# A change to a kernel

A Trainium2 kernel in raw Bass. Each change is traced through the code before it is run; then its result is given, and at the end why.

## The inputs

The reference program's inputs, by name, type and shape:

~~~text
x: float32 [128, 64, 384]
adj: float32 [128, 64, 64]
L0_gnn_Wq: float32 [384, 384]
L0_gnn_bq: float32 [384]
L0_gnn_Wk: float32 [384, 384]
L0_gnn_bk: float32 [384]
L0_gnn_Wv: float32 [384, 384]
L0_gnn_bv: float32 [384]
L0_gnn_beta: float32 []
L1_gnn_Wl: float32 [2, 384, 384]
L1_gnn_bl: float32 [2, 384]
L1_gnn_Ws: float32 [2, 384, 384]
L1_gnn_bs: float32 [2, 384]
L1_gnn_Wr: float32 [2, 384, 384]
L1_gnn_br: float32 [2, 384]
L1_gnn_ln_w: float32 [2, 384]
L1_gnn_ln_b: float32 [2, 384]
~~~

## The kernel

This version passes the check below. Parts that the changes do not touch are left out, as marked.

~~~python
from contextlib import ExitStack
import concourse.bass as bass
from concourse import mybir
ALU = mybir.AluOpType
ACT = mybir.ActivationFunctionType
F32 = mybir.dt.float32
F32R = mybir.dt.float32r
F16 = mybir.dt.float16
AX_X = mybir.AxisListType.X
P = 128
N = 64
G = P // N
T = 2
UN = T * P
UG = T * G
D = 384
C = D // P
H = 12
HD = D // H
HC = H // C
PAIRS = H // 2
BP = PAIRS // 2
VC = HD + 1
BANK = 512
LN_EPS = (1e-5, 1e-5, 1e-12, 1e-12)
MASKED = -9000000000000000.0
WQ, WK, WV = 0, 1, 2
def wround(r, which):
    return 3 + 3 * r + which
FILLS = (
    [("QK", k) for k in range(3)] + [("TE", 0), ("TE", 1)]
    + [("TF", 0), ("TF", 1), ("V", 0), ("V", 1), ("UE", 0), ("UF", 0)] + [("S", k) for k in range(4)]
    + [("DF", k) for k in range(3)] + [("AF", 0)] + [("DF", k) for k in range(3, 6)]
    + [("P", k) for k in range(4)] + [("TA", 0), ("TA", 1)]
    + [("DE", k) for k in range(3)] + [("CF", 0), ("CF", 1), ("AE", 0)] + [("DE", k) for k in range(3, 6)]
    + [("O", 0), ("O", 1), ("CE", 0), ("CE", 1)]
)
PER = {}
for _g, _k in FILLS:
    PER[_g] = PER.get(_g, 0) + 1
LAG = {"QK": 0, "V": 0, "S": 0, "P": 0, "O": 0, "TA": -1,
       "TE": 1, "UE": 1, "DE": 1, "AE": 1, "CE": 1,
       "TF": 2, "UF": 2, "DF": 2, "AF": 2, "CF": 2}
def banks():
    out, n = {}, 0
    for fill in FILLS:
        if fill[0] == "AF":
            out[fill] = (n + 4) % 8
        else:
            out[fill] = n % 8
            n += 1
    return out
BANK_OF = banks()
COUNTS = {
    "x_in": 16, "xres_in": 16, "adj0_in": 32, "adjE_in": 16, "adjF_in": 16,
    "qx_moved": 16 * HC, "x1_aged": 16, "x1_moved": 16, "stored": 16,
    "q_hi": 6, "tA_hi": 2, "tA_full": 2, "tE_hi": 2, "tF_hi": 3, "tF_full": 3, "v_hi": 2,
    "u_hhE": 2, "u_hhF": 2, "expE": 1, "expF": 1, "d_hiE": 4, "d_hiF": 4,
    "a_hiE": 1, "a_hiF": 1, "exp0": 2, "p_hi": 8,
    "q_lo": 6, "tE_lo": 2, "v_lo": 2, "a_loE": 1, "a_loF": 1, "d_fullE": 4, "d_fullF": 4, "hsE": 2, "hsF": 2,
    "u_sumE": 2, "u_sumF": 2, "u_maxE": 1, "u_maxF": 1, "u_subE": 1, "u_subF": 1,
    "esumE": 1, "esumF": 1, "easumE": 1, "easumF": 1, "denE": 1, "denF": 1, "rdenE": 1, "rdenF": 1,
    "attnE": 1, "attnF": 1, "diagE": 1, "diagF": 1,
    "s_t": 1, "madd": 1, "s_sum": 4, "s_max": 2, "p_lo": 8, "osum": 2, "o_ready": 2,
    "c_readyE": 2, "c_readyF": 2, "yg": 2, "yb": 2, "zE": 2, "z0": 2, "z1": 2, "out_ready": 2,
    "stats0": 2, "stats1": 2, "statsE": 2, "statsF": 2,
    "neg_mean0": 1, "neg_mean1": 1, "neg_meanE": 1, "mv0": 2, "mv1": 2, "mvE": 2, "mvF": 2, "ve0": 1, "ve1": 1, "veE": 1, "veF": 1,
    "d_loE": 4, "d_loF": 4, "tF_lo": 3, "tA_lo": 2, "eaE": 1, "eaF": 1, "deE": 1, "deF": 1, "maskedE": 2, "maskedF": 2,
    "shift0": 1, "shift1": 1, "shiftE": 1, "rstd0": 1, "rstd1": 1, "rstdE": 1, "rstdF": 1,
    "xb": 1, "s_sub": 2, "x1": 2,
}
def build(nc, x, adj, weights, cols, rows, biases, beta, out):
    U = x.shape[0] // UG
    ctx = ExitStack()
    with ctx:
        def sb(name, shape, dt=F32):
            return ctx.enter_context(nc.sbuf_tensor(name, shape, dt))
        w_hi = sb("w_hi", [P, 9, C, D], F32R)
        w_lo = sb("w_lo", [P, 9, C, D], F32R)
        param_cols = sb("param_cols", [P, 4, C])
        param_rows = sb("param_rows", [P, 3, D])
        beta_col = sb("beta_col", [P, 1])
        bias_rows = sb("bias_rows", [P, 6, D])
        ident = sb("ident", [P, P])
        eye = sb("eye", [P, N])
        later = sb("later", [P, P])
        earlier = sb("earlier", [P, P])
        half_power = sb("half_power", [P, T])
        x_ln = sb("x_ln", [P, T, D])
        x_res = sb("x_res", [P, T, D])
        adj0 = sb("adj0", [P, UG, N])
        madd = sb("madd", [P, UG, N])
        hT = {s: sb(f"hT_{s}", [P, C, 2, UN], F32R) for s in "AEF"}
        hT_full = sb("hT_full", [P, C, UN])
        q_both = sb("q_both", [P, 2, C, UN], F16)
        q_half = [q_both[:, half, :, :] for half in range(2)]
        k_half = [sb(f"k_{n}", [P, C, UN], F16) for n in ("hi", "lo")]
        qx_both = sb("qx_both", [P, 2 * C * UG, HC, N], F16)
        qx = [qx_both[:, half * C * UG:(half + 1) * C * UG, :, :] for half in range(2)]
        v_half = [sb(f"v_{n}", [P, T, H, VC], F16) for n in ("hi", "lo")]
        s = sb("s", [P, T, PAIRS, P])
        s_max = sb("s_max", [P, T, PAIRS * G])
        px = [sb(f"px_{n}", [P, T, H, G, N], F16) for n in ("hi", "lo")]
        o_rsum = sb("o_rsum", [P, T, H])
        o = hT_full[:, :, :].rearrange("p c n -> p (c n)").rearrange("p (t d) -> p t d", t=T)
        x1_mid = sb("x1_mid", [P, T, D])
        x1_old = sb("x1_old", [P, T, D])
        z1 = sb("z1", [P, T, D])
        adjs = {s_: sb(f"adj_{s_}", [P, T, N]) for s_ in "EF"}
        u_s = {s_: sb(f"u_{s_}", [P, T, N]) for s_ in "EF"}
        u_max = {s_: sb(f"u_max_{s_}", [P, T]) for s_ in "EF"}
        ea = {s_: sb(f"ea_{s_}", [P, T, N]) for s_ in "EF"}
        esum = {s_: sb(f"esum_{s_}", [P, T]) for s_ in "EF"}
        easum = {s_: sb(f"easum_{s_}", [P, T]) for s_ in "EF"}
        den = {s_: sb(f"den_{s_}", [P, T]) for s_ in "EF"}
        rden = {s_: sb(f"rden_{s_}", [P, T]) for s_ in "EF"}
        diag = {s_: sb(f"diag_{s_}", [P, T]) for s_ in "EF"}
        attn = {s_: sb(f"attn_{s_}", [P, T, G, N]) for s_ in "EF"}
        a_half = sb("a_half", [P, 2, T, P], F32R)
        a_masked = sb("a_masked", [P, 2, 2, T, P], F32R)
        d_half = sb("d_half", [P, T, 2, 2, D], F32R)
        d_full = sb("d_full", [P, 2, D])
        c_s = {s_: sb(f"c_{s_}", [P, T, D]) for s_ in "EF"}
        stats = {s_: sb(f"stats_{s_}", [P, T, 6]) for s_ in "01EF"}
        mv = {s_: sb(f"mv_{s_}", [P, T, 2]) for s_ in "01EF"}
        ve = {s_: sb(f"ve_{s_}", [P, T]) for s_ in "01EF"}
        rstd = {s_: sb(f"rstd_{s_}", [P, T]) for s_ in "01EF"}
        neg_mean = {s_: sb(f"neg_mean_{s_}", [P, T]) for s_ in "01E"}
        shift = {s_: sb(f"shift_{s_}", [P, T]) for s_ in "01E"}
        def chunks_of(*bufs):
            return [b[:, k * D:(k + 1) * D] for b in bufs for k in range(b.shape[1] // D)]
        early = chunks_of(px[0][:, :, :, :, :].rearrange("p t h g q -> p (t h g q)").bitcast(F32)[:, 0:C * D],
                          px[1][:, :, :, :, :].rearrange("p t h g q -> p (t h g q)").bitcast(F32)[:, 0:C * D],
                          qx[0].rearrange("p a b c -> p (a b c)").bitcast(F32)[:, 0:C * D])
        late = chunks_of(*(b[:, :, :].rearrange("p t d -> p (t d)") for b in (c_s["E"], c_s["F"], x1_old, x1_mid, z1)))
        w_landing = [early[n * C:(n + 1) * C] for n in range(3)] + 2 * [late[n * C:(n + 1) * C] for n in range(3)]
        bank = [ctx.enter_context(nc.psum_tensor(f"bank{b}", [P, BANK], F32)) for b in range(8)]
        sem = {n: ctx.enter_context(nc.semaphore(n)) for n in COUNTS}
        filled = {g: ctx.enter_context(nc.semaphore(f"filled_{g}")) for g in PER}
        const_in = ctx.enter_context(nc.semaphore("const_in"))
        w_in = [ctx.enter_context(nc.semaphore(f"w_in{n}")) for n in range(9)]
        bias_in = ctx.enter_context(nc.semaphore("bias_in"))
        w_hi_done = ctx.enter_context(nc.semaphore("w_hi_done"))
        w_lo_done = ctx.enter_context(nc.semaphore("w_lo_done"))
        pool_const = ctx.enter_context(nc.semaphore("pool_const"))
        zeroed = ctx.enter_context(nc.semaphore("zeroed"))
        dve_const = ctx.enter_context(nc.semaphore("dve_const"))
        def live(u):
            return not isinstance(u, int) or 0 <= u < U
        def is_first(u):
            return isinstance(u, int) and u == 0
        def due(name, u, k=None):
            return u * COUNTS[name] + (COUNTS[name] if k is None else k)
        def nth(g, u, k):
            return u * PER[g] + k + 1
        def ps(g, k):
            return bank[BANK_OF[g, k]]
        def wait_bank(pe, i, g, k):
            at = FILLS.index((g, k))
            mine = BANK_OF[g, k]
            earlier_fills = [(f, 0) for f in reversed(FILLS[:at])]
            for back in (1, 2, 3):
                earlier_fills += [(f, back) for f in reversed(FILLS)]
            for (pg, pk), back in earlier_fills:
                u = i - back - LAG[pg]
                if BANK_OF[pg, pk] == mine and live(u):
                    name, k_read = last_read(pg, pk)
                    pe.wait_ge(sem[name], due(name, u, k_read))
                    return
        def last_read(g, k):
            return {
                "QK": ("q_lo", 2 * k + 2), "V": ("v_lo", k + 1), "S": ("s_sum", k + 1),
                "P": ("p_lo", 2 * k + 2), "O": ("o_ready", k + 1), "TF": ("tF_hi", 2 + k),
                "TE": ("tE_lo", k + 1), "TA": ("tA_hi", k + 1),
                "U" + g[1:]: ("u_sum" + g[1:], 2), "A" + g[1:]: ("a_lo" + g[1:], 1),
                "D" + g[1:]: ("hs" + g[1:], k // 3 + 1) if k % 3 == 1 else ("d_full" + g[1:], 2 * (k // 3) + (k % 3) // 2 + 1),
                "C" + g[1:]: ("c_ready" + g[1:], k + 1),
            }[g]
        block = ctx.enter_context(nc.Block())
        SPECIAL_FIRST = range(-1, 3)
        LOOP = (3, U - 2)
        SPECIAL_LAST = range(U - 2, U + 3)
        def iterations(eng, body):
            for i in SPECIAL_FIRST:
                body(i)
            with eng.Fori(*LOOP) as i:
                body(i)
            for i in SPECIAL_LAST:
                body(i)
        @block.sync
        def _(sp):
            def x_rows(u):
                return x.rearrange("b n d -> (b n) d")[bass.ds(u * UN, UN), :].rearrange("(t p) d -> p t d", p=P)
            def adj_rows(u):
                return adj.rearrange("b i j -> (b i) j")[bass.ds(u * UN, UN), :].rearrange("(t p) j -> p t j", p=P)
            def load_adj0(u):
                src = adj[bass.ds(u * UG, UG), :, :].rearrange("g q k -> q g k")
                for h in range(2):
                    sp.dma_start(adj0[h * N:(h + 1) * N, :, :], src).then_inc(sem["adj0_in"], 16)
            sp.dma_start(x_ln[:, :, :], x_rows(0)).then_inc(sem["x_in"], 16)
            def load_weight(n):
                for c in range(C):
                    sp.dma_start(w_landing[n][c], weights[n, c * P:(c + 1) * P, :]).then_inc(w_in[n], 16)
# ... lines 204 to 215 left out
            def body(i):
# ... lines 217 to 236 left out
                                 .rearrange("(t p) d -> p t d", p=P), c_s["F"][:, :, :]).then_inc(sem["stored"], 16)
# ... lines 238 to 249 left out
                if live(i - 1):
                    if live(i - 2):
                        sp.wait_ge(sem["eaF"], due("eaF", i - 2))
                    sp.dma_start(adjs["F"][:, :, :], adj_rows(i - 1)).then_inc(sem["adjF_in"], 16)
                if live(i):
                    if live(i - 1):
                        sp.wait_ge(sem["eaE"], due("eaE", i - 1))
                    sp.dma_start(adjs["E"][:, :, :], adj_rows(i)).then_inc(sem["adjE_in"], 16)
                if live(i + 1) and live(i):
# ... lines 259 to 266 left out
        def _(pe):
            def transposes(i, g, stage_, src, u):
                for b, chunks in enumerate(((0, 1), (2,))):
                    wait_bank(pe, i, g, b)
                    for c in chunks:
                        for t in range(T):
                            col = (c - chunks[0]) * UN + t * P
                            last = nc.tensor.transpose(ps(g, b)[:, col:col + P], src[:, t, c * P:(c + 1) * P], ident[:, :])
                    last.then_inc(filled[g], 1)
            def project(out_ap, w, m, h_, node0, nodes, finish=None):
                n = 0
                for c in range(C):
                    for wh, hh in ((w_lo, 0), (w_hi, 1), (w_hi, 0)):
                        last = nc.tensor.matmul(out_ap, wh[:, w, c, m * P:(m + 1) * P], h_[:, c, hh, node0:node0 + nodes],
                                                start=(n == 0), stop=(n == 3 * C - 1))
                        n += 1
                return last
            def dense(out_ap, w, h_, t):
                n = 0
                for c in range(C):
                    for hh, wh in ((1, w_hi), (0, w_lo), (0, w_hi)):
                        last = nc.tensor.matmul(out_ap, h_[:, c, hh, t * P:(t + 1) * P], wh[:, w, c, :],
                                                start=(n == 0), stop=(n == 3 * C - 1))
                        n += 1
                return last
            def similarity(i, g, stage_):
                wait_bank(pe, i, g, 0)
                h_ = hT[stage_]
                for t in range(T):
                    tile = slice(t * P, (t + 1) * P)
                    both = ps(g, 0)[:, t * 2 * P:(t + 1) * 2 * P]
                    cross = ps(g, 0)[:, t * 2 * P + P:(t + 1) * 2 * P]
                    for c in range(C):
                        nc.tensor.matmul(both, h_[:, c, 0, tile], h_[:, c, :, tile], start=(c == 0), stop=False)
                        last = nc.tensor.matmul(cross, h_[:, c, 1, tile], h_[:, c, 0, tile], start=False, stop=(c == C - 1))
                last.then_inc(filled[g], 1)
            def weigh(i, g, stage_, r, t):
                for which in range(3):
                    wait_bank(pe, i, g, 3 * t + which)
                    dense(ps(g, 3 * t + which)[:, 0:D], wround(r, which), hT[stage_], t)\
                        .then_inc(filled[g], 1)
            def flip_attention(i, g, stage_, u):
                wait_bank(pe, i, g, 0)
                pe.wait_ge(sem["attn" + stage_], due("attn" + stage_, u))
                for t in range(T):
                    last = nc.tensor.transpose(ps(g, 0)[:, t * P:(t + 1) * P],
                                               attn[stage_][:, t, :, :].rearrange("p g j -> p (g j)"), ident[:, :])
                last.then_inc(filled[g], 1)
            def context(i, g, stage_, u):
# ... lines 316 to 339 left out
                                dst = ps("S", 2 * t + b)[:, (pp * G + g) * N:(pp * G + g + 1) * N]
# ... lines 341 to 345 left out
            def flip_probabilities(i, u):
                for t in range(T):
                    pe.wait_ge(sem["exp0"], due("exp0", u, t + 1))
                    for b in range(2):
                        wait_bank(pe, i, "P", 2 * t + b)
                        for pp in range(BP):
                            last = nc.tensor.transpose(ps("P", 2 * t + b)[:, pp * P:(pp + 1) * P],
                                                       s[:, t, BP * b + pp, :], ident[:, :])
                        last.then_inc(filled["P"], 1)
            def attend(i, u):
                pe.wait_ge(sem["v_lo"], due("v_lo", u))
                for t in range(T):
                    wait_bank(pe, i, "O", t)
                    pe.wait_ge(sem["p_lo"], due("p_lo", u, 4 * (t + 1)))
                    for h in range(H):
                        for n, (ph, vh) in enumerate(((1, 0), (0, 1), (0, 0))):
                            last = nc.tensor.matmul(ps("O", t)[:, h * VC:(h + 1) * VC],
                                                    px[ph][:, t, h, :, :].rearrange("p g q -> p (g q)"),
                                                    v_half[vh][:, t, h, :], start=(n == 0), stop=(n == 2))
                    last.then_inc(filled["O"], 1)
            def body(i):
                u0, uE, uF = i, i - 1, i - 2
                if live(u0):
                    if is_first(u0):
                        pe.wait_ge(w_lo_done, 3 * C)
                    pe.wait_ge(sem["tA_lo"], due("tA_lo", u0))
                    for b in range(3):
                        wait_bank(pe, i, "QK", b)
# ... lines 374 to 391 left out
                if live(uF):
                    pe.wait_ge(sem["tF_lo"], due("tF_lo", uF))
                    pe.wait_ge(sem["tF_hi"], due("tF_hi", uF))
                    similarity(i, "UF", "F")
# ... lines 396 to 423 left out
        def _(act):
            def split_weights(which):
                for n in which:
                    act.wait_ge(w_in[n], 16 * C)
                    for c in range(C):
                        nc.scalar.copy(w_hi[:, n, c, :], w_landing[n][c]).then_inc(w_hi_done, 1)
            split_weights(range(2))
            def norm_apply(which, u, dst, src, name):
                act.wait_ge(sem["shift" + which], due("shift" + which, u))
                act.wait_ge(sem["rstd" + which], due("rstd" + which, u))
                for t in range(T):
                    nc.scalar.activation(dst[:, t, :], src[:, t, :], ACT.Identity, bias=shift[which][:, t:t + 1],
                                         scale=rstd[which][:, t:t + 1]).then_inc(sem[name], 1)
            def relu_hi(g, stage_, u, hi_name):
                for b, chunks in enumerate(((0, 1), (2,))):
                    act.wait_ge(filled[g], nth(g, u, b))
                    nc.scalar.activation(hT[stage_][:, chunks[0]:chunks[-1] + 1, 0, :],
                                         ps(g, b)[:, 0:len(chunks) * UN].rearrange("p (c n) -> p c n", n=UN),
                                         ACT.Relu).then_inc(sem[hi_name], 1)
            def weigh_hi(stage_, u, t):
                if stage_ == "E" and live(u - 1):
                    act.wait_ge(filled["CF"], nth("CF", u - 1, t))
                for side in range(2):
                    act.wait_ge(sem["d_full" + stage_], due("d_full" + stage_, u, 2 * t + side + 1))
                    nc.scalar.copy(d_half[:, t, side, 0, :], d_full[:, side, :])\
                        .then_inc(sem["d_hi" + stage_], 1)
            def similarity_hi(g, stage_, u):
                act.wait_ge(filled[g], nth(g, u, 0))
                v = ps(g, 0)[:, :].rearrange("p (t x j) -> p t x j", t=T, x=2)
                for gr in range(G):
                    own = slice(gr * N, (gr + 1) * N)
                    nc.scalar.copy(u_s[stage_][own, :, :], v[own, :, 0, own]).then_inc(sem["u_hh" + stage_], 1)
            def similarity_exp(stage_, u):
                act.wait_ge(sem["u_sub" + stage_], due("u_sub" + stage_, u))
                nc.scalar.activation(u_s[stage_][:, :, :], u_s[stage_][:, :, :], ACT.Exp, scale=float(D) ** -0.5)\
                    .then_inc(sem["exp" + stage_], 1)
            def flip_hi(g, stage_, u):
                act.wait_ge(filled[g], nth(g, u, 0))
                nc.scalar.copy(a_half[:, 0, :, :], ps(g, 0)[:, 0:T * P].rearrange("p (t i) -> p t i", t=T))\
                    .then_inc(sem["a_hi" + stage_], 1)
            def query_key_hi(u, b):
                act.wait_ge(filled["QK"], nth("QK", u, b))
                for part in range(2):
                    m = 2 * b + part
                    dst = (q_half, k_half)[m // C][0]
                    nc.scalar.activation(dst[:, m % C, :], ps("QK", b)[:, part * UN:(part + 1) * UN], ACT.Identity,
                                         bias=param_cols[:, m // C, m % C:m % C + 1]).then_inc(sem["q_hi"], 1)
            def body(i):
# ... lines 472 to 484 left out
                if live(uF):
                    if live(u0 - 1):
                        act.wait_ge(sem["x1"], due("x1", u0 - 1))
                    if live(u0):
                        act.wait_ge(sem["tA_lo"], due("tA_lo", u0))
                    for c in range(C):
                        if c != 1:
# ... lines 492 to 527 left out
                    for n in range(2 * T):
                        act.wait_ge(filled["P"], nth("P", u0, n))
                        t, b = n // 2, n % 2
                        for g in range(G):
                            own = slice(g * N, (g + 1) * N)
                            nc.scalar.copy(px[0][own, t, 2 * BP * b:2 * BP * (b + 1), g, :],
                                           ps("P", n)[own, 0:BP * P].rearrange("p (h q) -> p h q", q=N))\
                                .then_inc(sem["p_hi"], 1)
                if live(i + 1):
                    for b, chunks in enumerate(((0, 1), (2,))):
                        act.wait_ge(filled["TA"], nth("TA", i + 1, b))
                        src = ps("TA", b)[:, 0:len(chunks) * UN].rearrange("p (c n) -> p c n", n=UN)
                        span = slice(chunks[0], chunks[-1] + 1)
                        nc.scalar.activation(hT_full[:, span, :], src, ACT.Relu).then_inc(sem["tA_full"], 1)
                        nc.scalar.activation(hT["A"][:, span, 0, :], src, ACT.Relu).then_inc(sem["tA_hi"], 1)
                if is_first(i + 1):
                    split_weights(range(3, 6))
                    act.wait_ge(const_in, 48)
                if live(uE):
                    weigh_hi("E", uE, 0)
                    flip_hi("AE", "E", uE)
                    weigh_hi("E", uE, 1)
            def exp_scores(u, t):
                act.wait_ge(sem["s_sub"], due("s_sub", u, t + 1))
                nc.scalar.activation(s[:, t, :, :], s[:, t, :, :], ACT.Exp).then_inc(sem["exp0"], 1)
            iterations(act, body)
        @block.gpsimd
        def _(pool):
            nc.gpsimd.memset(ident[:, :], 0.0)
            nc.gpsimd.memset(later[:, :], 0.0)
            nc.gpsimd.memset(half_power[:, :], -0.5)
            nc.gpsimd.memset(earlier[:, :], 0.0).then_inc(pool_const, 1)
            pool.wait_ge(pool_const, 1)
            for g in range(G):
                own = slice(g * N, (g + 1) * N)
                nc.gpsimd.memset(later[own, own], 1.0)
                last = nc.gpsimd.memset(earlier[own, own], 1.0)
            last.then_inc(pool_const, 1)
            pool.wait_ge(pool_const, 2)
            nc.gpsimd.affine_select(out=ident[:, :], in_=ident[:, :], compare_op=ALU.not_equal, fill=1.0,
                                    base=0, pattern=[[-1, P]], channel_multiplier=1)
            nc.gpsimd.affine_select(out=later[:, :], in_=later[:, :], compare_op=ALU.is_gt, fill=0.0,
                                    base=0, pattern=[[-1, P]], channel_multiplier=1)
            nc.gpsimd.affine_select(out=earlier[:, :], in_=earlier[:, :], compare_op=ALU.is_gt, fill=0.0,
                                    base=0, pattern=[[1, P]], channel_multiplier=-1).then_inc(pool_const, 2)
            def zero_fill():
                pool.wait_ge(w_lo_done, 3 * C)
                for half in range(2):
                    nc.gpsimd.memset(qx[half].rearrange("p a b c -> p (a b c)").bitcast(F32), 0.0)
                for half in range(2):
                    last = nc.gpsimd.memset(px[half][:, :, :, :, :].rearrange("p t h g q -> p (t h g q)").bitcast(F32), 0.0)
                last.then_inc(zeroed, 1)
            def inverse_root(which, u):
                pool.wait_ge(sem["ve" + which], due("ve" + which, u))
                nc.gpsimd.tensor_tensor(rstd[which][:, :], ve[which][:, :], half_power[:, :], ALU.pow)\
                    .then_inc(sem["rstd" + which], 1)
                if which != "F":
                    pool.wait_ge(sem["neg_mean" + which], due("neg_mean" + which, u))
                    pool.wait_ge(sem["rstd" + which], due("rstd" + which, u))
                    nc.gpsimd.tensor_tensor(shift[which][:, :], neg_mean[which][:, :], rstd[which][:, :], ALU.mult)\
                        .then_inc(sem["shift" + which], 1)
            def weigh_adjacency(stage_, u):
                pool.wait_ge(sem["adj" + stage_ + "_in"], due("adj" + stage_ + "_in", u))
                pool.wait_ge(sem["exp" + stage_], due("exp" + stage_, u))
                nc.gpsimd.tensor_tensor(ea[stage_][:, :, :], u_s[stage_][:, :, :], adjs[stage_][:, :, :], ALU.mult)\
                    .then_inc(sem["ea" + stage_], 1)
            def diagonal(stage_, u):
                pool.wait_ge(sem["attn" + stage_], due("attn" + stage_, u))
                nc.gpsimd.tensor_tensor(u_s[stage_][:, :, :], attn[stage_][:, :, 0, :],
                                        eye[:, :].unsqueeze(1).to_broadcast([P, T, N]), ALU.mult)\
                    .then_inc(sem["de" + stage_], 1)
            def weigh_lo(stage_, u, t):
                for side in range(2):
                    pool.wait_ge(sem["d_hi" + stage_], due("d_hi" + stage_, u, 2 * t + side + 1))
                    nc.gpsimd.tensor_tensor(d_half[:, t, side, 1, :], d_full[:, side, :], d_half[:, t, side, 0, :].bitcast(F32), ALU.subtract)\
                        .then_inc(sem["d_lo" + stage_], 1)
            def subtract_max(u, t):
                pool.wait_ge(sem["s_max"], due("s_max", u, t + 1))
                rows_of = s[:, t, :, :].rearrange("p a (g k) -> p (a g) k", k=N)
                nc.gpsimd.tensor_tensor(rows_of, rows_of, s_max[:, t, :].unsqueeze(2).to_broadcast([P, PAIRS * G, N]),
                                        ALU.subtract).then_inc(sem["s_sub"], 1)
            def mask(stage_, u):
                pool.wait_ge(sem["a_lo" + stage_], due("a_lo" + stage_, u))
                pool.wait_ge(sem["a_hi" + stage_], due("a_hi" + stage_, u))
                src = a_half[:, :, :, :].rearrange("p x t i -> p (x t) i").bitcast(F32)
                for side, m in enumerate((later, earlier)):
                    nc.gpsimd.tensor_tensor(a_masked[:, side, :, :, :].rearrange("p x t i -> p (x t) i"), src,
                                            m[:, :].unsqueeze(1).to_broadcast([P, 2 * T, P]), ALU.mult)\
                        .then_inc(sem["masked" + stage_], 1)
            def body(i):
                u0, uE, uF = i, i - 1, i - 2
                if live(uF):
                    for c in range(C):
                        pool.wait_ge(sem["tF_hi"], due("tF_hi", uF, c + 1))
                        pool.wait_ge(sem["tF_full"], due("tF_full", uF, c + 1))
                        nc.gpsimd.tensor_tensor(hT["F"][:, c, 1, :], hT_full[:, c, :],
                                                hT["F"][:, c, 0, :].bitcast(F32), ALU.subtract).then_inc(sem["tF_lo"], 1)
                if live(uE):
                    weigh_adjacency("E", uE)
                if live(uF):
                    weigh_adjacency("F", uF)
                if live(u0):
                    subtract_max(u0, 0)
                if live(u0):
                    subtract_max(u0, 1)
                if live(i + 1):
                    inverse_root("0", i + 1)
                if live(uF):
                    weigh_lo("F", uF, 0)
                    mask("F", uF)
                    weigh_lo("F", uF, 1)
                if live(u0):
                    pool.wait_ge(sem["xres_in"], due("xres_in", u0))
                    nc.gpsimd.tensor_tensor(x_res[:, :, :], x_res[:, :, :],
                                            param_rows[:, 0:1, :].to_broadcast([P, T, D]), ALU.add)\
                        .then_inc(sem["xb"], 1)
                if live(uF):
                    diagonal("F", uF)
                if live(uE):
                    diagonal("E", uE)
                if live(i + 1):
                    for b, span in enumerate((slice(0, 2), slice(2, 3))):
                        pool.wait_ge(sem["tA_hi"], due("tA_hi", i + 1, b + 1))
                        pool.wait_ge(sem["tA_full"], due("tA_full", i + 1, b + 1))
                        nc.gpsimd.tensor_tensor(hT["A"][:, span, 1, :], hT_full[:, span, :],
                                                hT["A"][:, span, 0, :].bitcast(F32), ALU.subtract)\
                            .then_inc(sem["tA_lo"], 1)
                if is_first(i + 1):
                    zero_fill()
                    pool.wait_ge(const_in, 48)
                if live(uE):
                    weigh_lo("E", uE, 0)
                    mask("E", uE)
                    weigh_lo("E", uE, 1)
                if live(u0):
                    pool.wait_ge(sem["xb"], due("xb", u0))
                    for t in range(T):
                        pool.wait_ge(sem["o_ready"], due("o_ready", u0, t + 1))
                        nc.gpsimd.tensor_tensor(x_res[:, t, :], o[:, t, :], x_res[:, t, :], ALU.add)\
                            .then_inc(sem["x1"], 1)
                    inverse_root("1", u0)
                if live(uE):
                    inverse_root("E", uE)
                if live(uF):
                    inverse_root("F", uF)
            iterations(pool, body)
        @block.vector
        def _(dve):
            def split_weights(which):
                for n in which:
                    for c in range(C):
                        dve.wait_ge(w_hi_done, C * n + c + 1)
                        nc.vector.tensor_tensor(w_lo[:, n, c, :], w_landing[n][c], w_hi[:, n, c, :].bitcast(F32),
                                                ALU.subtract).then_inc(w_lo_done, 1)
            for half in range(2):
                nc.vector.memset(v_half[half][:, :, :, HD:VC], 1.0 - half)
            dve.wait_ge(pool_const, 4)
            nc.vector.tensor_tensor(eye[:, :], ident[:, 0:N], ident[:, N:P], ALU.add).then_inc(dve_const, 1)
            def norm_stats(which, u, srcs, names):
                eps = LN_EPS["01EF".index(which)]
                for t in range(T):
                    if names:
                        dve.wait_ge(sem[names], due(names, u, None if COUNTS[names] != T else t + 1))
                    nc.vector.bn_stats(stats[which][:, t, :], srcs[:, t, :]).then_inc(sem["stats" + which], 1)
                dve.wait_ge(sem["stats" + which], due("stats" + which, u))
                nc.vector.memset(ve[which][:, :], eps)
                for t in range(T):
                    nc.vector.bn_aggr(mv[which][:, t, :], stats[which][:, t, :]).then_inc(sem["mv" + which], 1)
                dve.wait_ge(sem["mv" + which], due("mv" + which, u))
                nc.vector.tensor_tensor(ve[which][:, :], ve[which][:, :], mv[which][:, :, 1], ALU.add)\
                    .then_inc(sem["ve" + which], 1)
                if which != "F":
                    nc.vector.tensor_scalar(neg_mean[which][:, :], mv[which][:, :, 0], -1.0, None, ALU.mult)\
                        .then_inc(sem["neg_mean" + which], 1)
            def relu_lo(g, stage_, u, hi_name, lo_name):
                for b, chunks in enumerate(((0, 1), (2,))):
                    dve.wait_ge(sem[hi_name], due(hi_name, u, b + 1))
                    span = slice(chunks[0], chunks[-1] + 1)
                    nc.vector.scalar_tensor_tensor(hT[stage_][:, span, 1, :],
                                                   ps(g, b)[:, 0:len(chunks) * UN].rearrange("p (c n) -> p c n", n=UN), 0.0,
                                                   hT[stage_][:, span, 0, :].bitcast(F32), ALU.max, ALU.subtract)\
                        .then_inc(sem[lo_name], 1)
            def similarity_softmax_1(g, stage_, u):
                dve.wait_ge(sem["u_hh" + stage_], due("u_hh" + stage_, u))
                v = ps(g, 0)[:, :].rearrange("p (t x j) -> p t x j", t=T, x=2)
                for gr in range(G):
                    own = slice(gr * N, (gr + 1) * N)
                    nc.vector.tensor_tensor(u_s[stage_][own, :, :], v[own, :, 1, own], u_s[stage_][own, :, :], ALU.add)\
                        .then_inc(sem["u_sum" + stage_], 1)
                dve.wait_ge(sem["u_sum" + stage_], due("u_sum" + stage_, u))
                nc.vector.tensor_reduce(u_max[stage_][:, :], u_s[stage_][:, :, :], AX_X, ALU.max)\
                    .then_inc(sem["u_max" + stage_], 1)
                dve.wait_ge(sem["u_max" + stage_], due("u_max" + stage_, u))
                nc.vector.tensor_tensor(u_s[stage_][:, :, :], u_s[stage_][:, :, :],
                                        u_max[stage_][:, :].unsqueeze(2).to_broadcast([P, T, N]), ALU.subtract)\
                    .then_inc(sem["u_sub" + stage_], 1)
            def similarity_softmax_2(stage_, u):
                dve.wait_ge(sem["exp" + stage_], due("exp" + stage_, u))
                nc.vector.tensor_reduce(esum[stage_][:, :], u_s[stage_][:, :, :], AX_X, ALU.add)\
                    .then_inc(sem["esum" + stage_], 1)
                dve.wait_ge(sem["ea" + stage_], due("ea" + stage_, u))
                nc.vector.tensor_reduce(easum[stage_][:, :], ea[stage_][:, :, :], AX_X, ALU.add)\
                    .then_inc(sem["easum" + stage_], 1)
                dve.wait_ge(sem["esum" + stage_], due("esum" + stage_, u))
                dve.wait_ge(sem["easum" + stage_], due("easum" + stage_, u))
                nc.vector.scalar_tensor_tensor(den[stage_][:, :], esum[stage_][:, :], 1e-10, easum[stage_][:, :],
                                               ALU.mult, ALU.add).then_inc(sem["den" + stage_], 1)
                dve.wait_ge(sem["den" + stage_], due("den" + stage_, u))
                nc.vector.reciprocal(rden[stage_][:, :], den[stage_][:, :]).then_inc(sem["rden" + stage_], 1)
                dve.wait_ge(sem["rden" + stage_], due("rden" + stage_, u))
                nc.vector.tensor_tensor(attn[stage_][:, :, :, :],
                                        ea[stage_][:, :, :].unsqueeze(2).to_broadcast([P, T, G, N]),
                                        rden[stage_][:, :].unsqueeze(2).unsqueeze(3).to_broadcast([P, T, G, N]), ALU.mult)\
                    .then_inc(sem["attn" + stage_], 1)
            def diagonal_sum(stage_, u):
                dve.wait_ge(sem["de" + stage_], due("de" + stage_, u))
                nc.vector.tensor_reduce(diag[stage_][:, :], u_s[stage_][:, :, :], AX_X, ALU.add)\
                    .then_inc(sem["diag" + stage_], 1)
            def weigh_full(g, stage_, r, u, t):
                for which in range(3):
                    dve.wait_ge(filled[g], nth(g, u, 3 * t + which))
                    if which == 1:
                        if stage_ == "F" and live(u - 1):
                            dve.wait_ge(sem["stored"], due("stored", u - 1))
                        dst, name = c_s[stage_][:, t, :], "hs"
                    else:
                        if t == 1:
                            dve.wait_ge(sem["d_lo" + stage_], due("d_lo" + stage_, u, which // 2 + 1))
                        elif stage_ == "E" and live(u - 1):
                            dve.wait_ge(sem["d_loF"], due("d_loF", u - 1, 3 + which // 2))
                        elif stage_ == "F":
                            dve.wait_ge(sem["d_loE"], due("d_loE", u, 3 + which // 2))
                        dst, name = d_full[:, which // 2, :], "d_full"
                    nc.vector.tensor_tensor(dst, ps(g, 3 * t + which)[:, 0:D], bias_rows[:, 3 * r + which, :], ALU.add)\
                        .then_inc(sem[name + stage_], 1)
            def flip_lo(g, stage_, u):
                dve.wait_ge(sem["a_hi" + stage_], due("a_hi" + stage_, u))
                nc.vector.tensor_tensor(a_half[:, 1, :, :], ps(g, 0)[:, 0:T * P].rearrange("p (t i) -> p t i", t=T),
                                        a_half[:, 0, :, :].bitcast(F32), ALU.subtract).then_inc(sem["a_lo" + stage_], 1)
            def add_same(g, stage_, u):
                dve.wait_ge(sem["diag" + stage_], due("diag" + stage_, u))
                dve.wait_ge(sem["hs" + stage_], due("hs" + stage_, u))
                for t in range(T):
                    dve.wait_ge(filled[g], nth(g, u, t))
                    nc.vector.scalar_tensor_tensor(c_s[stage_][:, t, :], c_s[stage_][:, t, :], diag[stage_][:, t:t + 1],
                                                   ps(g, t)[:, 0:D], ALU.mult, ALU.add)\
                        .then_inc(sem["c_ready" + stage_], 1)
            def score_sums(u, t):
                for b in range(2):
                    dve.wait_ge(filled["S"], nth("S", u, 2 * t + b))
                    nc.vector.scalar_tensor_tensor(
                        s[:, t, BP * b:BP * (b + 1), :],
                        ps("S", 2 * t + b)[:, 0:BP * P].rearrange("p (a k) -> p a k", a=BP), float(HD) ** -0.5,
                        madd[:, G * t:G * (t + 1), :].rearrange("p g k -> p (g k)").unsqueeze(1)
                        .to_broadcast([P, BP, P]), ALU.mult, ALU.add).then_inc(sem["s_sum"], 1)
                dve.wait_ge(sem["s_sum"], due("s_sum", u, 2 * (t + 1)))
                nc.vector.tensor_reduce(s_max[:, t, :], s[:, t, :, :].rearrange("p a (g k) -> p (a g) k", k=N),
                                        AX_X, ALU.max).then_inc(sem["s_max"], 1)
            def query_key_lo(u, b):
                dve.wait_ge(sem["q_hi"], due("q_hi", u, 2 * b + 2))
                for part in range(2):
                    m = 2 * b + part
                    half = (q_half, k_half)[m // C]
                    nc.vector.scalar_tensor_tensor(half[1][:, m % C, :], ps("QK", b)[:, part * UN:(part + 1) * UN],
                                                   param_cols[:, m // C, m % C:m % C + 1], half[0][:, m % C, :],
                                                   ALU.add, ALU.subtract).then_inc(sem["q_lo"], 1)
            def body(i):
                u0, uE, uF, uO = i, i - 1, i - 2, i - 3
                if live(u0):
                    query_key_lo(u0, 0)
                    query_key_lo(u0, 1)
                if live(uO):
                    dve.wait_ge(sem["rstdF"], due("rstdF", uO))
                    for t in range(T):
                        nc.vector.scalar_tensor_tensor(c_s["F"][:, t, :], c_s["F"][:, t, :], mv["F"][:, t, 0:1],
                                                       param_rows[:, 1, :], ALU.subtract, ALU.mult)\
                            .then_inc(sem["yg"], 1)
                    for t in range(T):
                        dve.wait_ge(sem["yg"], due("yg", uO, t + 1))
                        nc.vector.scalar_tensor_tensor(c_s["F"][:, t, :], c_s["F"][:, t, :], rstd["F"][:, t:t + 1],
                                                       param_rows[:, 2, :], ALU.mult, ALU.add)\
                            .then_inc(sem["yb"], 1)
                if live(u0):
                    query_key_lo(u0, 2)
                if live(uE):
                    relu_lo("TE", "E", uE, "tE_hi", "tE_lo")
                if live(uO):
                    dve.wait_ge(sem["x1_moved"], due("x1_moved", uO))
                    for t in range(T):
                        dve.wait_ge(sem["yb"], due("yb", uO, t + 1))
                        nc.vector.scalar_tensor_tensor(c_s["F"][:, t, :], c_s["F"][:, t, :], 0.0, x1_old[:, t, :],
                                                       ALU.max, ALU.add).then_inc(sem["out_ready"], 1)
                if live(u0):
                    dve.wait_ge(sem["adj0_in"], due("adj0_in", u0))
                    nc.vector.tensor_scalar(madd[:, :, :], adj0[:, :, :], 0.0, MASKED, ALU.is_le, ALU.mult)\
                        .then_inc(sem["s_t"], 1)
                    for t in range(T):
                        dve.wait_ge(sem["v_hi"], due("v_hi", u0, t + 1))
                        nc.vector.tensor_tensor(v_half[1][:, t, :, 0:HD], ps("V", t)[:, 0:D].rearrange("p (h d) -> p h d", h=H),
                                                v_half[0][:, t, :, 0:HD], ALU.subtract).then_inc(sem["v_lo"], 1)
                    dve.wait_ge(sem["s_t"], due("s_t", u0))
                    nc.vector.scalar_tensor_tensor(madd[:, :, :], adj0[:, :, :], beta_col[:, 0:1], madd[:, :, :],
                                                   ALU.mult, ALU.add).then_inc(sem["madd"], 1)
                if live(uE):
                    similarity_softmax_1("UE", "E", uE)
                if live(uF):
                    similarity_softmax_1("UF", "F", uF)
                if live(u0):
                    dve.wait_ge(sem["madd"], due("madd", u0))
                    score_sums(u0, 0)
                if live(uF):
                    similarity_softmax_2("F", uF)
                if live(u0):
                    score_sums(u0, 1)
                if live(i + 1):
                    norm_stats("0", i + 1, x_ln, "x_in")
                    if is_first(i + 1):
                        split_weights(range(6))
                        dve.wait_ge(const_in, 48)
                if is_first(u0):
                    split_weights(range(6, 9))
                if is_first(uE):
                    dve.wait_ge(bias_in, 16)
                if live(uF):
                    weigh_full("DF", "F", 1, uF, 0)
                    flip_lo("AF", "F", uF)
                if live(uE):
                    similarity_softmax_2("E", uE)
                if live(uF):
                    weigh_full("DF", "F", 1, uF, 1)
                if live(u0):
                    for n in range(2 * T):
                        t, b = n // 2, n % 2
                        dve.wait_ge(sem["p_hi"], due("p_hi", u0, 2 * n + 2))
                        for g in range(G):
                            own = slice(g * N, (g + 1) * N)
                            at = (own, t, slice(2 * BP * b, 2 * BP * (b + 1)), g)
                            nc.vector.tensor_tensor(px[1][at], ps("P", n)[own, 0:BP * P].rearrange("p (h q) -> p h q", q=N),
                                                    px[0][at], ALU.subtract).then_inc(sem["p_lo"], 1)
                if live(uE):
                    diagonal_sum("E", uE)
                    weigh_full("DE", "E", 0, uE, 0)
                if live(uF):
                    diagonal_sum("F", uF)
                    add_same("CF", "F", uF)
                if live(uE):
                    flip_lo("AE", "E", uE)
                if live(uF):
                    norm_stats("F", uF, c_s["F"], "c_readyF")
                if live(uE):
                    weigh_full("DE", "E", 0, uE, 1)
                if live(u0):
                    if live(uF):
                        dve.wait_ge(sem["tF_lo"], due("tF_lo", uF))
                    if live(i + 1):
                        dve.wait_ge(sem["tA_lo"], due("tA_lo", i + 1))
                    for t in range(T):
                        dve.wait_ge(filled["O"], nth("O", u0, t))
                        v = ps("O", t)[:, 0:H * VC].rearrange("p (h c) -> p h c", c=VC)
                        nc.vector.reciprocal(o_rsum[:, t, :], v[:, :, HD]).then_inc(sem["osum"], 1)
                        dve.wait_ge(sem["osum"], due("osum", u0, t + 1))
                        nc.vector.tensor_tensor(o[:, t, :].rearrange("p (h d) -> p h d", h=H), v[:, :, 0:HD],
                                                o_rsum[:, t, :].unsqueeze(2).to_broadcast([P, H, HD]), ALU.mult)\
                            .then_inc(sem["o_ready"], 1)
                if live(uE):
                    add_same("CE", "E", uE)
                if live(u0):
                    norm_stats("1", u0, x_res, "x1")
                if live(uE):
                    norm_stats("E", uE, c_s["E"], "c_readyE")
            iterations(dve, body)
def kernel(x, adj, L0_gnn_Wq, L0_gnn_bq, L0_gnn_Wk, L0_gnn_bk, L0_gnn_Wv, L0_gnn_bv, L0_gnn_beta, L1_gnn_Wl, L1_gnn_bl,
           L1_gnn_Ws, L1_gnn_bs, L1_gnn_Wr, L1_gnn_br, L1_gnn_ln_w, L1_gnn_ln_b):
    import numpy as np
    import concourse.bacc as bacc
    from concourse.bass_utils import run_bass_kernel_spmd
    rounds = [np.asarray(w)[r].T for r in range(2) for w in (L1_gnn_Wl, L1_gnn_Ws, L1_gnn_Wr)]
    by_feature = [L0_gnn_bq, L0_gnn_bk, L1_gnn_ln_w[0], L1_gnn_ln_b[0]]
    arrays = {
        "x": np.asarray(x), "adj": np.asarray(adj),
        "weights": np.stack([np.asarray(w) for w in (L0_gnn_Wq, L0_gnn_Wk, L0_gnn_Wv)] + rounds),
        "cols": np.stack([np.asarray(b) for b in by_feature]).reshape(4, C, P).transpose(2, 0, 1),
        "rows": np.concatenate([np.asarray(b) for b in (L0_gnn_bv, L1_gnn_ln_w[1], L1_gnn_ln_b[1])]),
        "biases": np.concatenate([np.asarray(b)[r] for r in range(2) for b in (L1_gnn_bl, L1_gnn_bs, L1_gnn_br)])
                    .reshape(6, D),
        "beta": np.asarray(L0_gnn_beta).reshape(1),
    }
    arrays = {n: np.ascontiguousarray(a) for n, a in arrays.items()}
    nc = bacc.Bacc("TRN2", target_bir_lowering=False, num_devices=1)
    args = [nc.dram_tensor(n, a.shape, mybir.dt.from_np(a.dtype), kind="ExternalInput").ap() for n, a in arrays.items()]
    out = nc.dram_tensor("out", arrays["x"].shape, F32, kind="ExternalOutput").ap()
    build(nc, *args, out)
    return run_bass_kernel_spmd(nc, [arrays], core_ids=[0]).results[0]["out"]
~~~

## The check

Each version is built for the chip and then run in the instruction-level simulator with its race detector on. The run must end, and the outputs must be finite and agree with the reference within bounds. A version can fail by a data race, a semaphore race, a deadlock, NaN or inf, wrong values, a read of memory that it has not written, or a refusal by the build. The simulator fills memory that was never written with NaN and refuses most reads of bytes that still belong to an earlier tile. The race detector takes semaphore waits and drains, with what follows from them, as order. Queue order serves between TensorE's matmuls and transposes, except in the row-tile case below; on another engine it does not order a compute instruction's write after an earlier compute instruction's read, whatever the distance. It also counts as data races, when nothing orders them, two engines on one PSUM bank and 32-partition quadrant, reads included; two matmuls from different row tiles of one tiling mode into one bank and quadrant; and two Pool instructions in which different Q7 cores both read or both write the same 16 partitions, the cores being counted from each operand's start partition. A wait on an engine's compute instruction covers its earlier compute instructions. Most reads of SBUF or PSUM bytes last written under another tensor's name are refused, padding included.

## Change 1, to the kernel above

~~~diff
--- before.py
+++ after.py
@@ -60,12 +60,12 @@
     "q_lo": 6, "tE_lo": 2, "v_lo": 2, "a_loE": 1, "a_loF": 1, "d_fullE": 4, "d_fullF": 4, "hsE": 2, "hsF": 2,
     "u_sumE": 2, "u_sumF": 2, "u_maxE": 1, "u_maxF": 1, "u_subE": 1, "u_subF": 1,
     "esumE": 1, "esumF": 1, "easumE": 1, "easumF": 1, "denE": 1, "denF": 1, "rdenE": 1, "rdenF": 1,
-    "attnE": 1, "attnF": 1, "diagE": 1, "diagF": 1,
+    "attnE": 1, "attnF": 1, "deE": 1, "deF": 1, "diagE": 1, "diagF": 1,
     "s_t": 1, "madd": 1, "s_sum": 4, "s_max": 2, "p_lo": 8, "osum": 2, "o_ready": 2,
     "c_readyE": 2, "c_readyF": 2, "yg": 2, "yb": 2, "zE": 2, "z0": 2, "z1": 2, "out_ready": 2,
     "stats0": 2, "stats1": 2, "statsE": 2, "statsF": 2,
     "neg_mean0": 1, "neg_mean1": 1, "neg_meanE": 1, "mv0": 2, "mv1": 2, "mvE": 2, "mvF": 2, "ve0": 1, "ve1": 1, "veE": 1, "veF": 1,
-    "d_loE": 4, "d_loF": 4, "tF_lo": 3, "tA_lo": 2, "eaE": 1, "eaF": 1, "deE": 1, "deF": 1, "maskedE": 2, "maskedF": 2,
+    "d_loE": 4, "d_loF": 4, "tF_lo": 3, "tA_lo": 2, "eaE": 1, "eaF": 1, "maskedE": 2, "maskedF": 2,
     "shift0": 1, "shift1": 1, "shiftE": 1, "rstd0": 1, "rstd1": 1, "rstdE": 1, "rstdF": 1,
     "xb": 1, "s_sub": 2, "x1": 2,
 }
@@ -591,11 +591,6 @@
                 pool.wait_ge(sem["exp" + stage_], due("exp" + stage_, u))
                 nc.gpsimd.tensor_tensor(ea[stage_][:, :, :], u_s[stage_][:, :, :], adjs[stage_][:, :, :], ALU.mult)\
                     .then_inc(sem["ea" + stage_], 1)
-            def diagonal(stage_, u):
-                pool.wait_ge(sem["attn" + stage_], due("attn" + stage_, u))
-                nc.gpsimd.tensor_tensor(u_s[stage_][:, :, :], attn[stage_][:, :, 0, :],
-                                        eye[:, :].unsqueeze(1).to_broadcast([P, T, N]), ALU.mult)\
-                    .then_inc(sem["de" + stage_], 1)
             def weigh_lo(stage_, u, t):
                 for side in range(2):
                     pool.wait_ge(sem["d_hi" + stage_], due("d_hi" + stage_, u, 2 * t + side + 1))
@@ -641,10 +636,6 @@
                     nc.gpsimd.tensor_tensor(x_res[:, :, :], x_res[:, :, :],
                                             param_rows[:, 0:1, :].to_broadcast([P, T, D]), ALU.add)\
                         .then_inc(sem["xb"], 1)
-                if live(uF):
-                    diagonal("F", uF)
-                if live(uE):
-                    diagonal("E", uE)
                 if live(i + 1):
                     for b, span in enumerate((slice(0, 2), slice(2, 3))):
                         pool.wait_ge(sem["tA_hi"], due("tA_hi", i + 1, b + 1))
@@ -739,10 +730,15 @@
                                         ea[stage_][:, :, :].unsqueeze(2).to_broadcast([P, T, G, N]),
                                         rden[stage_][:, :].unsqueeze(2).unsqueeze(3).to_broadcast([P, T, G, N]), ALU.mult)\
                     .then_inc(sem["attn" + stage_], 1)
-            def diagonal_sum(stage_, u):
-                dve.wait_ge(sem["de" + stage_], due("de" + stage_, u))
-                nc.vector.tensor_reduce(diag[stage_][:, :], u_s[stage_][:, :, :], AX_X, ALU.add)\
-                    .then_inc(sem["diag" + stage_], 1)
+            def diagonals(stages):
+                for stage_, u in stages:
+                    nc.vector.tensor_tensor(u_s[stage_][:, :, :], attn[stage_][:, :, 0, :],
+                                            eye[:, :].unsqueeze(1).to_broadcast([P, T, N]), ALU.mult)\
+                        .then_inc(sem["de" + stage_], 1)
+                for stage_, u in stages:
+                    dve.wait_ge(sem["de" + stage_], due("de" + stage_, u))
+                    nc.vector.tensor_reduce(diag[stage_][:, :], u_s[stage_][:, :, :], AX_X, ALU.add)\
+                        .then_inc(sem["diag" + stage_], 1)
             def weigh_full(g, stage_, r, u, t):
                 for which in range(3):
                     dve.wait_ge(filled[g], nth(g, u, 3 * t + which))
@@ -855,6 +851,7 @@
                     similarity_softmax_2("E", uE)
                 if live(uF):
                     weigh_full("DF", "F", 1, uF, 1)
+                diagonals([(stage_, u) for stage_, u in (("F", uF), ("E", uE)) if live(u)])
                 if live(u0):
                     for n in range(2 * T):
                         t, b = n // 2, n % 2
@@ -865,10 +862,8 @@
                             nc.vector.tensor_tensor(px[1][at], ps("P", n)[own, 0:BP * P].rearrange("p (h q) -> p h q", q=N),
                                                     px[0][at], ALU.subtract).then_inc(sem["p_lo"], 1)
                 if live(uE):
-                    diagonal_sum("E", uE)
                     weigh_full("DE", "E", 0, uE, 0)
                 if live(uF):
-                    diagonal_sum("F", uF)
                     add_same("CF", "F", uF)
                 if live(uE):
                     flip_lo("AE", "E", uE)
~~~

### Trace

1. The hunks, in order.
- COUNTS: "deE" and "deF" move next to "diagE". Each count stays 1 and only the order of the dictionary changes.
- Pool: `def diagonal` goes, with its `pool.wait_ge(sem["attn" + stage_], ...)`, its write of u_s and its increment of de.
- Pool body: the calls `diagonal("F", uF)` and `diagonal("E", uE)` go.
- Vector: `diagonal_sum` becomes `diagonals(stages)`. It holds a tensor_tensor from attn and eye into u_s with an increment of de, then a wait on de and the reduce into diag.
- Vector body: the call of `diagonals` stands after `weigh_full("DF", "F", 1, uF, 1)` and before the px loop.
- Vector body: the two later calls of `diagonal_sum` go.

2. COUNTS. `sem` is built from the names of COUNTS, and both names remain, one each. `due("deE", u)` is u + 1, and one increment per unit comes from the Vector engine, as it did from Pool. No semaphore gains a second incrementer. This closes.

3. Operands of the moved instruction. The output u_s is [128, 2, 64] in SBUF, F32. attn[:, :, 0, :] has the same shape, and eye is broadcast over t. All start at partition 0, so the two SBUF inputs share a start quadrant. The operation is legal on VectorE, and no PSUM is involved.

4. The removed Pool wait on attn. Did another access lean on it? Pool writes ea[E] for unit u in `weigh_adjacency`, and Vector reads ea[E] of unit u-1 in the attn instruction. Pool waits for expE of unit u. ACT's exp waits for u_subE of unit u, which Vector issues after attnE of u-1. A wait on u_sub covers the earlier Vector instructions, so the overwrite of ea stays ordered. F has the same chain through u_subF and expF.

5. The write of u_s by the new instruction. Its earlier readers are the esum reduce on Vector and Pool's `weigh_adjacency`. Before attn is issued, `similarity_softmax_2` has `dve.wait_ge(sem["esum" + stage_], ...)` and a wait on ea. Both readers are finished when the Vector queue passes those lines, so the overwrite is ordered.

6. The read of eye. Vector wrote it in its preamble with an increment of dve_const. Before trip i = 1 the Vector queue has passed waits on its own later instructions, for example `dve.wait_ge(sem["stats" + which], ...)` in trip -1. A wait on a later instruction covers the earlier write.

7. The read of attn. In the old code Pool waited for attn, a cross-engine wait. The new tensor_tensor has no wait in front of it inside `diagonals`; the only wait there is on de, and it comes after all the products. The writer is the last instruction of `similarity_softmax_2`:
`nc.vector.tensor_tensor(attn[stage_][:, :, :, :], ...).then_inc(sem["attn" + stage_], 1)`.
Writer and reader are now on the same Vector queue. Does something between them order the read?

8. Stage F in a middle trip, i = 5, uF = 3. attnF(3) is issued in `similarity_softmax_2("F", 3)`. Later comes `similarity_softmax_2("E", 4)`, whose waits on esumE, denE and rdenE are on Vector instructions issued after attnF(3). Those waits cover attnF(3), so the F product reads finished bytes. In the last trip with uF live, i = U + 1, uE = U is not live. There `flip_lo("AF", ...)` waits for a_hiF, which ACT raises after filled AF, and PE's `flip_attention` begins with `pe.wait_ge(sem["attn" + stage_], ...)`. Stage F is ordered in each trip.

9. Stage E in trip i = 1: uE = 0 is live, uF = -1 is not. The Vector queue issues `similarity_softmax_2("E", 0)`, ending in attnE(0). `weigh_full("DF", ...)` is skipped. The list for `diagonals` is [("E", 0)], so the next Vector instruction is the tensor_tensor that reads attn[E][:, :, 0, :]. Between the two stands no wait at all: the preceding waits, up to rdenE >= 1, lie before the write of attnE(0), and none names attnE.

10. Does Vector's queue order close this? The Trainium skill states that the per-instruction drain on VectorE is no data-visibility fence and that a same-engine read after a write needs a semaphore, with stale reads measured for a direct successor. The detector counts waits and drains as order, and queue order only for TensorE. Every other dependent pair in this function, such as den to reciprocal and rden to attn, has a wait between. This pair has none, so it is unordered.

11. Stage E in the middle trip, i = 5. Between attnE(4) and its product stand `weigh_full("DF", "F", 1, 3, 1)` and the F product. The waits there are filled DF 4 to 6, stored, and d_loF 1 and 2. The d_loF values come from the t = 0 halves, which Vector fed before attnE. PE's AE fill, which needs attnE, stands after DF 3 to 5 in FILLS. No printed wait there names attnE. Trip 1 already decides the matter without this one.

12. The reduce. It waits for de of its unit before reading u_s, so that pair is ordered. The next unit's attn write follows Vector's wait on de, so it cannot overtake the product's read. `add_same` still waits for diag.

13. Deadlock. de is now raised by Vector ahead of its own wait, with nothing from another engine in between. Pool loses waits and gains none, so no cycle arises from the moved code.

14. Weighing. One fault was found, certain on every schedule: in trip i = 1 Vector reads attn[E] directly after writing it, with no wait on attnE. Values in the simulator may come out right, but the detector should report the write and the read as unordered. The forecast is a data race on attn_E at unit 0.

Verdict before the run: it fails with a data race (chance of passing: 4 in 100).

### Result

The version failed with a data race.

~~~text
RaceCondition: Single-core race (core 0)
READ(attn_E) without proper synchronization with prior op WRITE(attn_E) which is DVE instruction #113, but this READ is only synchronized with DVE instructions through #112.
Prior Instruction I-4649 : DVE TensorTensor wait:S[rdenE]>=1 out=[dt.float32@attn_E_set:[[256, 128], [1, 256]]] in=[dt.float32@ea_E_set:[[128, 128], [64, 2], [0, 2], [1, 64]], dt.float32@rden_E_set:[[2, 128], [1, 2], [0, 2], [0, 64]]] op=AluOpType.mult  update:S[attnE]++1
Current Instruction I-4650 : DVE TensorTensor out=[dt.float32@u_E_set:[[128, 128], [1, 128]]] in=[dt.float32@attn_E_set:[[256, 128], [128, 2], [1, 64]], dt.float32@eye_set:[[64, 128], [0, 2], [1, 64]]] op=AluOpType.mult  update:S[deE]++1
~~~

## Trying a fix

Step 9 found this fault: I-4649 is the last instruction of `similarity_softmax_2("E", 0)`, DVE #113, and I-4650 is the product in `diagonals`. The read is synchronized only through #112. Change 1 dropped `diagonal`'s wait on attn; each product needs that wait, on DVE, for both stages.

~~~diff
--- before.py
+++ after.py
@@ -733,4 +733,5 @@
             def diagonals(stages):
                 for stage_, u in stages:
+                    dve.wait_ge(sem["attn" + stage_], due("attn" + stage_, u))
                     nc.vector.tensor_tensor(u_s[stage_][:, :, :], attn[stage_][:, :, 0, :],
                                             eye[:, :].unsqueeze(1).to_broadcast([P, T, N]), ALU.mult)\
~~~

The wait names the increment carried by the attn write itself, so the product reads finished bytes in every trip. That write is already issued on the same queue, so the wait cannot deadlock, and no count changes. The remaining risk is an access that leaned on the old DVE wait for Pool's de. The printed overwrites of ve, d_full and o have their own waits on Pool through rstd, x1, d_lo and tA_lo, so a hidden second race is unlikely. Chance of passing: 93 in 100.

The patched version passed the check.

The run confirms that the reported pair is ordered once the wait stands before the product; the patched version was not run on a chip. The patch cures the fault, keeps the product on Vector and gives up no part of the change. The cause's "each product needs that wait" is too strong: step 8 finds stage F already ordered, so its wait there is spare, and no run tested it alone.

## Why change 1 failed

The deciding rule is the check's: waits and drains order, and queue order serves only TensorE. The Trainium skill agrees that a same-engine read after a write on VectorE needs a semaphore. Before the change, Pool's `pool.wait_ge(sem["attn" + stage_], ...)` protected the product.

Harm on a chip is possible but not shown: the skill reports stale tails measured on trn2 when an instruction directly follows its writer without a semaphore, and this product skips the last 64 of the 256 elements per partition that its writer writes. This kernel was not run on a chip.

The trace in hindsight. The forecast was right. Step 9 decided it, and step 10 supplied the rule.

Step 8 rests partly on PE's calling order, which is left out; its quoted `flip_attention` wait is printed. Step 8 is false in saying that the function "begins with" that wait: it begins with `wait_bank(pe, i, g, 0)`, and the wait on attn comes second, still before the transposes, so the conclusion is not changed. The result settles the doubt whether the detector takes Vector's queue as order for a read that directly follows its write: it does not. Step 11's middle trip stays undecided, since the failing run stopped earlier and the patched version has the wait in every trip.

To carry over. When an instruction moves to the queue of the engine that produces its input, TensorE aside, check that the wait on that input moved too or that another wait between the two covers the writer, above all in edge trips where skipped blocks make writer and reader neighbours.
